# A change to a kernel

A Trainium2 kernel in Tile. Each change is traced through the code before it is run; then its result is given, and at the end why.

## The inputs

From the reference program:

~~~python
kernel_name = 'mk_adj_ffn_d1_adj_512_3b07e3'
def setup_inputs(seed: int = 0):
    np.random.seed(seed)
    _w = jnp.asarray
    def _rec_inputs():
        import jax
        import jax.numpy as jnp
        _gk = jax.random.key(seed)
        x = -0.0005207 + 1.001 * jax.random.normal(jax.random.fold_in(_gk, 1), (4096, 512), jnp.float32)
        _w = (1.0 + jnp.arange(4096, dtype=jnp.float32)) ** -0.5
        _w = _w / _w.mean()
        _pij = jnp.clip(0.00390625 * _w[:, None] * _w[None, :], 0.0, 1.0)
        _a = jax.random.uniform(jax.random.fold_in(_gk, 2), (4096, 4096)) < _pij
        _af = _a.astype(jnp.float32)
        adj = _af
        return x, adj
    x, adj = _rec_inputs()
    def _L0_gnn_setup():
        import jax, jax.numpy as jnp
        import numpy as np
        N = 4096
        INPUT_DIM = 512
        KEY_DIM = 64
        OUT_DIM = 512
        N_HEADS = 8
        IDENTITY_BIAS = 0.01
        MASK_VAL = 1e+16
        def _xavier(key, shape, gain=np.sqrt(2.0)):
            std = gain * np.sqrt(2.0 / (shape[-2] + shape[-1]))
            return jax.random.normal(key, shape, dtype=jnp.float32) * np.float32(std)
        key = jax.random.key(seed)
        kx, ka, kk, kq, kv, ko = jax.random.split(key, 6)
        node_matrix = jax.random.normal(kx, (N, INPUT_DIM), dtype=jnp.float32)
        adjacency_matrix = jax.random.bernoulli(ka, 0.01, (N, N)).astype(jnp.float32)
        Wks = _xavier(kk, (N_HEADS, INPUT_DIM, KEY_DIM))
        Wqs = _xavier(kq, (N_HEADS, INPUT_DIM, KEY_DIM))
        Wvs = _xavier(kv, (N_HEADS, INPUT_DIM, KEY_DIM))
        Wo = _xavier(ko, (N_HEADS, KEY_DIM, OUT_DIM))
        return {'node_matrix': node_matrix, 'adjacency_matrix': adjacency_matrix, 'Wks': Wks, 'Wqs': Wqs, 'Wvs': Wvs, 'Wo': Wo}
    _L0_gnn_all = _L0_gnn_setup()
    _L0_gnn_in = {k: v for k, v in _L0_gnn_all.items() if k in ('Wks', 'Wqs', 'Wvs', 'Wo', )}
    del _L0_gnn_all
    def _L0_ffn_setup():
        import jax, jax.numpy as jnp
        import numpy as np
        B, T, D = (4, 2048, 512)
        E, H, K = (8, 512, 2)
        key = jax.random.key(seed)
        ks = jax.random.split(key, 8)
        s_in = 1.0 / np.sqrt(D)
        s_h = 1.0 / np.sqrt(H)
        return {'x': jax.random.normal(ks[0], (B, T, D), dtype=jnp.float32), 'Wg': jax.random.uniform(ks[1], (D, E), jnp.float32, -s_in, s_in), 'bg': jax.random.uniform(ks[2], (E,), jnp.float32, -s_in, s_in), 'W1': jax.random.uniform(ks[3], (E, D, H), jnp.float32, -s_in, s_in), 'b1': jax.random.uniform(ks[4], (E, H), jnp.float32, -s_in, s_in), 'W2': jax.random.uniform(ks[5], (E, H, H), jnp.float32, -s_h, s_h), 'b2': jax.random.uniform(ks[6], (E, H), jnp.float32, -s_h, s_h)}
    _L0_ffn_all = _L0_ffn_setup()
    _L0_ffn_in = {k: v for k, v in _L0_ffn_all.items() if k in ('Wg', 'bg', 'W1', 'b1', 'W2', 'b2', )}
    del _L0_ffn_all
    return {
        "x": x,
        "adj": adj,
        "L0_gnn_Wks": _L0_gnn_in["Wks"],
        "L0_gnn_Wqs": _L0_gnn_in["Wqs"],
        "L0_gnn_Wvs": _L0_gnn_in["Wvs"],
        "L0_gnn_Wo": _L0_gnn_in["Wo"],
        "L0_ffn_Wg": _L0_ffn_in["Wg"],
        "L0_ffn_bg": _L0_ffn_in["bg"],
        "L0_ffn_W1": _L0_ffn_in["W1"],
        "L0_ffn_b1": _L0_ffn_in["b1"],
        "L0_ffn_W2": _L0_ffn_in["W2"],
        "L0_ffn_b2": _L0_ffn_in["b2"],
    }
~~~

## The kernel

This version passes the check below. Parts that the changes do not touch are left out, as marked.

~~~python
import math
from contextlib import ExitStack
import concourse.bass as bass
import concourse.tile as tile
from concourse import mybir
from concourse.bass import ts
from concourse.masks import make_identity
from concourse._compat import with_exitstack
F32 = mybir.dt.float32
BF16 = mybir.dt.bfloat16
I32 = mybir.dt.int32
AF = mybir.ActivationFunctionType
ALU = mybir.AluOpType
AX = mybir.AxisListType
PSUM = bass.MemoryType.PSUM
DRAM = bass.MemoryType.DRAM
P = 128
EPS = 1e-5
IDENTITY_BIAS = 0.01
MASK_VAL = 1e16
LISTED = [
    28, 20, 18, 16, 15, 14, 13, 13, 12, 12, 11, 11, 11, 10, 10, 10,
    10, 10, 9, 9, 9, 9, 9, 9, 9, 8, 8, 8, 8, 8, 8, 8,
]
@with_exitstack
def kernel_body(
    ctx: ExitStack,
    tc: tile.TileContext,
    x: bass.AP,
    adj: bass.AP,
    adjT: bass.AP,
    Wks: bass.AP,
    Wqs: bass.AP,
    Wvs: bass.AP,
    Wo: bass.AP,
    Wg: bass.AP,
    bg: bass.AP,
    W1: bass.AP,
    b1: bass.AP,
    W2: bass.AP,
    b2: bass.AP,
    out: bass.AP,
):
    nc = tc.nc
    N, D = x.shape
    H, KD = Wo.shape[0], Wo.shape[1]
    E, _, HID = W1.shape
    DC = D // P
    HC = HID // P
    NT = N // P
    TB = 512
    NTB = N // TB
    TPB = TB // P
    NP = H * KD // P
    KV = 2 * H * KD
    SP, PE = mybir.EngineType.SP, mybir.EngineType.PE
    DIAG = math.exp(IDENTITY_BIAS)
    LOW, HIGH = 1e-25, 1e37
    R = N + P
    NB = (2 * N + E * (P - 1)) // P
    W = D + 4
    listed = [min(n, NT) for n in LISTED]
    at = [sum(listed[:i]) for i in range(NT + 1)]
    const = ctx.enter_context(tc.tile_pool(name="const", bufs=1))
    dram = ctx.enter_context(tc.tile_pool(name="dram", bufs=1, space=DRAM))
    qT_d = dram.tile([P, NP, N], F32, name="qT_d")
    kT_d = dram.tile([P, NP, N], F32, name="kT_d")
    kv_d = dram.tile([N + 1, KV], F32, name="kv_d")
    xs_d = dram.tile([E * R + P, W], F32, name="xs_d")
    adjT_rows = adjT.rearrange("i k q -> (i k) q")
    ident = const.tile([P, P], F32, name="ident")
    make_identity(nc, ident)
    ones = const.tile([P, P], BF16, name="ones")
    nc.vector.memset(ones, 1.0)
    below = const.tile([P, P], BF16, name="below")
# ... lines 76 to 79 left out
    number = const.tile([P, 1], F32, name="number")
    nc.gpsimd.iota(number, pattern=[[0, 1]], base=0, channel_multiplier=1,
                   allow_small_or_imprecise_dtypes=True)
    key_of = const.tile([P, at[NT]], I32, name="key_of")
    mask_of = const.tile([P, at[NT]], I32, name="mask_of")
    longer = const.tile([P, NT], F32, name="longer")
    fine = const.tile([P, NT, 2], F32, name="fine")
    wo = const.tile([P, NP, D], F32, name="wo")
    Q4 = P // 4
    wg = const.tile([P, DC, Q4], F32, name="wg")
    nc.vector.memset(wg, 0.0)
    bg_sb = const.tile([P, E], F32, name="bg_sb")
    gather4 = const.tile([P, E], F32, name="gather4")
# ... lines 93 to 95 left out
    start_e = const.tile([P, E], F32, name="start_e")
    nc.gpsimd.iota(start_e, pattern=[[R, E]], base=0, channel_multiplier=0,
                   allow_small_or_imprecise_dtypes=True)
    before = const.tile([P, E, E], F32, name="before")
# ... lines 100 to 102 left out
    kth = const.tile([P, 2, E], F32, name="kth")
    nc.vector.memset(kth[:, 0], 0.0)
    nc.vector.memset(kth[:, 1], 1.0)
    ids = const.tile([P, NT], F32, name="ids")
    nc.gpsimd.iota(ids, pattern=[[P, NT]], base=0, channel_multiplier=1,
                   allow_small_or_imprecise_dtypes=True)
    count = const.tile([P, E], BF16, name="count")
    nc.vector.memset(count, 0.0)
    nth = const.tile([P, NB], F32, name="nth")
    nc.gpsimd.iota(nth, pattern=[[1, NB]], base=0, channel_multiplier=0,
                   allow_small_or_imprecise_dtypes=True)
    full = const.tile([P, NT], F32, name="full")
    nc.gpsimd.iota(full, pattern=[[P, NT]], base=0, channel_multiplier=0,
                   allow_small_or_imprecise_dtypes=True)
    first = const.tile([P, NB], F32, name="first")
    table = const.tile([1, 2 * NB + E], I32, name="table")
    redo = const.tile([1, 1], I32, name="redo")
    def mean_var(pool, mv, xin, name):
        stats = pool.tile([P, nc.vector.BN_STATS_DIM], F32, tag="stats", name=f"stats_{name}")
        nc.vector.bn_stats(stats, xin)
        nc.vector.bn_aggr(mv[:, :2], stats)
    def inverse_root(mv):
        m, v, r, t = (mv[:, :, j] for j in range(4))
        nc.vector.tensor_scalar_add(v, v, EPS)
        nc.vector.tensor_scalar(
            r.bitcast(I32), v.bitcast(I32), -0.5, float(0x5F3759DF), op0=ALU.mult, op1=ALU.add
        )
        for _ in range(3):
            nc.vector.scalar_tensor_tensor(t, r, -0.5, r, op0=ALU.mult, op1=ALU.mult)
            nc.vector.tensor_mul(t, t, v)
            nc.vector.scalar_tensor_tensor(r, t, 1.5, r, op0=ALU.add, op1=ALU.mult)
        nc.vector.scalar_tensor_tensor(t, m, -1.0, r, op0=ALU.mult, op1=ALU.mult)
    def normalize(dst, xin, mv):
        nc.scalar.activation(dst, xin, AF.Identity, bias=mv[:, 3:4], scale=mv[:, 2:3])
    def transposed(psum, dst, src, name, tag="pt"):
        pt = psum.tile([P, DC, P], F32, tag=tag, name=f"pt_{name}")
        for c in range(DC):
            nc.tensor.transpose(pt[:, c, :], src[:, ts(c, P)], ident)
        nc.scalar.copy(dst, pt)
    C = N // P
    G = 4
    NX = C + 3
    CHUNK = 14
    with tc.tile_pool(name="adjT", bufs=3) as ap, tc.tile_pool(
        name="wqkv", bufs=1
    ) as wp, tc.tile_pool(name="p1", bufs=3) as work, tc.tile_pool(
        name="p1b", bufs=2
    ) as block, tc.tile_pool(name="lists", bufs=2) as lp, tc.tile_pool(
        name="ps1t", bufs=2, space=PSUM
    ) as ps_t, tc.tile_pool(name="ps1", bufs=3, space=PSUM) as ps, tc.tile_pool(
        name="ps1a", bufs=1, space=PSUM
    ) as ps_a, tc.tile_pool(
        name="ps1l", bufs=2, space=PSUM
    ) as ps_l, tc.manual_schedule():
        w = {n: wp.tile([P, DC, H * KD], F32, name=f"w{n}") for n in "kvq"}
        xts = {}
        def load_x(i):
            xts[i] = work.tile([P, D], F32, tag="xt", bufs=6, name=f"xt_{i}")
            nc.sync.dma_start(out=xts[i], in_=x[ts(i, P), :])
        for i in range(TPB):
            load_x(i)
        for n, src, queue in (("k", Wks, nc.scalar), ("v", Wvs, nc.scalar), ("q", Wqs, nc.sync)):
            for c in range(DC):
                queue.dma_start(out=w[n][:, c], in_=src[ts(c, P), :])
        nc.sync.dma_start(
            out=wo, in_=Wo.rearrange("h k o -> (h k) o").rearrange("(c p) o -> p c o", p=P)
        )
        nc.sync.dma_start(out=wg[:, :, :E], in_=Wg.rearrange("(c p) e -> p c e", p=P))
        nc.sync.dma_start(out=bg_sb, in_=bg.partition_broadcast(P))
        one_f = lp.tile([P, NT], F32, bufs=1, name="one_f")
        nc.vector.memset(one_f, 1.0)
        step = lp.tile([P, P], BF16, bufs=1, name="step")
# ... lines 175 to 178 left out
        other = lp.tile([P, NT], F32, bufs=1, name="other")
        part = lp.tile([P, NT], F32, bufs=1, name="part")
# ... lines 181 to 188 left out
        slots = lp.tile([P, max(listed) * P], F32, bufs=1, name="slots")
        nc.gpsimd.iota(slots, pattern=[[1, max(listed) * P]], base=0, channel_multiplier=0,
                       allow_small_or_imprecise_dtypes=True)
        slot_of = lp.tile([P, NT], F32, bufs=1, name="slot_of")
        nc.gpsimd.iota(slot_of, pattern=[[P, NT]], base=P, channel_multiplier=1,
                       allow_small_or_imprecise_dtypes=True)
        room = lp.tile([P, NT], F32, bufs=1, name="room")
        for i in range(NT):
            nc.gpsimd.memset(room[:, i : i + 1], float(listed[i] * P))
        again_c = lp.tile([P, G, C], F32, bufs=1, name="again_c")
        zero = lp.tile([1, KV], F32, bufs=1, name="zero")
        def list_constants():
            nc.vector.tensor_sub(step, ident, step)
            nc.vector.tensor_mul(other, other, part)
            nc.vector.tensor_scalar(other, other, -1.0, 1.0, op0=ALU.mult, op1=ALU.add)
            nc.vector.memset(again_c, 1.0)
            nc.vector.memset(again_c[:, :, 0:1], 0.0)
            nc.vector.memset(zero, 0.0)
            nc.sync.dma_start(out=kv_d[N : N + 1, :], in_=zero)
        adj_in, flags, base, row_x, started, rows_of = {}, {}, {}, {}, {}, {}
        def load_adj(i):
            adj_in[i] = ap.tile([P, C, P], F32, tag="a", name=f"adjT_{i}")
            nc.sync.dma_start(out=adj_in[i], in_=adjT[i, :N].rearrange("(p c) q -> p c q", c=C))
        def neighbours(i):
            g, j = divmod(i, G)
            if j == 0:
                flags[g] = lp.tile([P, G, C], F32, tag="flags", name=f"flags_{g}")
            nc.vector.tensor_reduce(flags[g][:, j, :], adj_in.pop(i), axis=AX.X, op=ALU.max)
        def count_1(g):
            f = flags.pop(g)
            nc.vector.tensor_mul(
                f, f, other[:, ts(g, G)].unsqueeze(2).to_broadcast([P, G, C])
            )
            upto = lp.tile([P, G, C], F32, tag="upto", name=f"upto_{g}")
# ... lines 223 to 226 left out
            x_g = lp.tile([P, G, NX], BF16, tag="x", name=f"x_{g}")
            nc.vector.tensor_copy(x_g[:, :, :C], upto)
            row_x[g] = x_g
        def count_2(g):
            x_g = row_x[g]
            pb = ps_a.tile([P, 2, G], F32, tag="a", name=f"pb_{g}")
            nc.tensor.matmul(pb[:, 0], below, x_g[:, :, C - 1], start=True, stop=True)
            nc.tensor.matmul(pb[:, 1], ones, x_g[:, :, C - 1], start=True, stop=True)
            base[g] = pb
        def count_3(g):
            x_g, pb = row_x[g], base[g]
            b = lp.tile([P, G], F32, tag="base", name=f"base_{g}")
            nc.vector.tensor_copy(b, pb[:, 0])
            nc.vector.tensor_tensor(longer[:, ts(g, G)], pb[:, 1], room[:, ts(g, G)], op=ALU.is_gt)
            most = lp.tile([P, G, NT], F32, tag="most", name=f"most_{g}")
            nc.vector.tensor_tensor(
# ... lines 243 to 245 left out
            hi = lp.tile([P, G], F32, tag="hi", name=f"hi_{g}")
            nc.vector.tensor_reduce(hi, most, axis=AX.X, op=ALU.add)
            lo = lp.tile([P, G], F32, tag="lo", name=f"lo_{g}")
# ... lines 249 to 253 left out
        def steps(g):
            pd = ps_a.tile([P, G, NX], F32, tag="a", name=f"pd_{g}")
            nc.tensor.matmul(pd, step, row_x[g], start=True, stop=True)
            x_g = lp.tile([P, G, NX], BF16, tag="dx", name=f"dx_{g}")
            nc.scalar.copy(x_g, pd)
            row_x[g] = x_g
        def begun(i):
            g, j = divmod(i, G)
            n = listed[i] * P
            started[i] = lp.tile([P, n], BF16, tag="started", name=f"started_{i}")
            nc.gpsimd.tensor_scalar(
                started[i], slots[:, :n], base[g][:, j : j + 1], None, op0=ALU.is_ge
            )
        def chunks(i):
            return [(t0, min(CHUNK, listed[i] - t0)) for t0 in range(0, listed[i], CHUNK)]
        def list_rows(i, k):
            g, j = divmod(i, G)
            t0, m = chunks(i)[k]
            pr = ps_l.tile([P, CHUNK, NX], F32, tag="l", name=f"pr_{i}_{t0}")
            for t in range(m):
                nc.tensor.matmul(
                    pr[:, t, :], started[i][:, ts(t0 + t, P)], row_x[g][:, j, :],
                    start=True, stop=True,
                )
            rows_of[i, k] = pr
        def list_keys(i, k):
            t0, m = chunks(i)[k]
            pr = rows_of.pop((i, k))
            within = lp.tile([P, m], F32, tag="within", name=f"within_{i}_{t0}")
            nc.vector.scalar_tensor_tensor(
# ... lines 284 to 287 left out
            past = lp.tile([P, m, C], F32, tag="past", name=f"past_{i}_{t0}")
# ... lines 289 to 292 left out
            key = lp.tile([P, m], F32, tag="key", name=f"key_{i}_{t0}")
# ... lines 294 to 301 left out
        def tokens_1(i):
            b, t = divmod(i, TPB)
            if t == 0:
                mvs[b] = block.tile([P, TPB, 4], F32, tag="mv", name=f"mv_{b}")
            mean_var(work, mvs[b][:, t], xts[i], f"a{i}")
            if b == 0 and t == 0:
                inverse_root(mvs[b][:, :1])
            elif t == TPB - 1:
                inverse_root(mvs[b][:, int(b == 0) :])
        def tokens_2(i):
            b, t = divmod(i, TPB)
            xns[i] = work.tile([P, D], F32, tag="xn", name=f"xn_{i}")
            normalize(xns[i], xts.pop(i), mvs[b][:, t])
        def tokens_3(i):
            b, t = divmod(i, TPB)
            if t == 0:
                xTs[b] = block.tile([P, DC, TB], F32, tag="xT", name=f"xT_{b}")
            transposed(ps_t, xTs[b][:, :, ts(t, P)], xns.pop(i), f"a{i}")
        def lists_at(g, s):
            def rows(i):
                for k in range(len(chunks(i))):
                    list_rows(i, k)
                    if k:
                        list_keys(i, k - 1)
            def keys(i):
                list_keys(i, len(chunks(i)) - 1)
            i = g * G
            if s == 0:
                count_1(g)
                return [lambda: count_2(g)]
            if s == 1:
                count_3(g)
                begun(i)
                return [lambda: steps(g)]
            if s == 2:
                begun(i + 1)
                return []
            if s == 3:
                return [lambda: rows(i)]
            if s == 4:
                keys(i)
                begun(i + 2)
                return [lambda: rows(i + 1)]
            if s == 5:
                keys(i + 1)
                begun(i + 3)
                return [lambda: rows(i + 2)]
            if s == 6:
                keys(i + 2)
                return [lambda: rows(i + 3)]
            keys(i + 3)
            return []
        def project_kv(b, t):
            i = b * TPB + t
            row = work.tile([P, 2, H * KD], F32, tag="kv", name=f"kv_{i}")
            for s, n in enumerate("kv"):
                pv = ps.tile([P, H * KD], F32, tag="mm", name=f"p{n}_{i}")
                for c in range(DC):
                    nc.tensor.matmul(
                        pv, xTs[b][:, c, ts(t, P)], w[n][:, c, :],
                        start=(c == 0), stop=(c == DC - 1),
                    )
                nc.scalar.copy(row[:, s], pv)
            nc.sync.dma_start(out=kv_d[ts(i, P), :], in_=row.rearrange("p s d -> p (s d)"))
        def project_q(b, p, qT):
            pq = ps.tile([P, TB], F32, tag="mm", name=f"pq_{b}_{p}")
            for c in range(DC):
                nc.tensor.matmul(
                    pq, w["q"][:, c, ts(p, P)], xTs[b][:, c, :],
                    start=(c == 0), stop=(c == DC - 1),
                )
            nc.scalar.mul(qT[:, p, :], pq, KD ** -0.5)
# ... lines 374 to 386 left out
        for u in range(8 * NTB + 1):
# ... lines 388 to 395 left out
            if b < NTB:
# ... lines 397 to 405 left out
                else:
                    if s == 4:
                        qT = block.tile([P, NP, TB], F32, tag="qT", name=f"qT_{b}")
                    project_q(b, s - 4, qT)
                    if s == 7:
                        nc.sync.dma_start(out=qT_d[:, :, ts(b, TB)], in_=qT)
                if b + 1 < NTB and s >= 4:
                    tokens_3(nxt + s - 4)
            if u - 2 in load_at:
                neighbours(load_at[u - 2])
            for f in due:
                f()
    def gate_0(pt, row):
        for c in range(DC):
            nc.tensor.transpose(pt[:, c, :], row[:, ts(c, P)], ident)
    def gate_1(i, xT, psum, tag):
        pg = psum.tile([P, P], F32, tag=tag, name=f"pg_{i}")
        for c in range(DC):
            nc.tensor.matmul(
                pg[c * Q4 : (c + 1) * Q4], wg[:, c, :], xT[:, c, :], start=True, stop=True,
                tile_position=(0, c * Q4),
            )
        return pg
    def gate_2(i, pg, pool):
        l4 = pool.tile([P, P], F32, tag="l4", name=f"l4_{i}")
        nc.scalar.copy(l4, pg)
        return l4
    def gate_3(i, l4, psum, tag):
        pl = psum.tile([P, E], F32, tag=tag, name=f"pl_{i}")
        nc.tensor.matmul(pl, l4, gather4, start=True, stop=True)
        return pl
    def route_1(m, l, pool, name):
        own = l.unsqueeze(3).to_broadcast([P, m, E, E])
        other = l.unsqueeze(2).to_broadcast([P, m, E, E])
        ahead = pool.tile([P, m, E, E], F32, tag="ahead", name=f"ahead_{name}")
        nc.vector.tensor_tensor(ahead, other, own, op=ALU.is_gt)
        same = pool.tile([P, m, E, E], F32, tag="same", name=f"same_{name}")
        nc.vector.tensor_tensor(same, other, own, op=ALU.is_equal)
        nc.vector.tensor_mul(same, same, before.unsqueeze(1).to_broadcast([P, m, E, E]))
        nc.vector.tensor_add(ahead, ahead, same)
        rank = pool.tile([P, m, E], F32, tag="rank", name=f"rank_{name}")
        nc.vector.tensor_reduce(rank, ahead, axis=AX.X, op=ALU.add)
        chosen = pool.tile([P, m, E], BF16, tag="chosen", name=f"chosen_{name}")
        nc.vector.tensor_single_scalar(chosen, rank, 2.0, op=ALU.is_lt)
        counts = pool.tile([P, m, E], BF16, tag="counts", name=f"counts_{name}")
        nc.vector.tensor_copy(counts, count.unsqueeze(1).to_broadcast([P, m, E]))
        if m > 1:
            more = pool.tile([P, E], F32, tag="chosen_m", name=f"chosen_m_{name}")
# ... lines 454 to 460 left out
    def route_2(m, chosen, counts, psum, tag, name):
        pp = psum.tile([P, m, E], F32, tag=tag, name=f"pp_{name}")
        nc.tensor.matmul(pp, below, chosen, start=True, stop=False)
        for j in range(m - 1):
            nc.tensor.matmul(
                pp[:, j + 1 :], ones,
                chosen[:, j].unsqueeze(1).to_broadcast([P, m - 1 - j, E]),
                start=False, stop=False,
            )
        nc.tensor.matmul(pp, ones, counts, start=False, stop=True)
        return pp
    def route_3(m, l, rank, pp, rows, pool, name):
        place = pool.tile([P, m, E], F32, tag="place", name=f"place_{name}")
        nc.vector.tensor_add(place, pp, start_e.unsqueeze(1).to_broadcast([P, m, E]))
        is_k = pool.tile([P, m, 2, E], F32, tag="is_k", name=f"is_k_{name}")
        nc.vector.tensor_tensor(
            is_k, rank.unsqueeze(2).to_broadcast([P, m, 2, E]),
            kth.unsqueeze(1).to_broadcast([P, m, 2, E]), op=ALU.is_equal,
        )
        part = pool.tile([P, m, 2, E], F32, tag="part", name=f"part_{name}")
        top = pool.tile([P, m, 2], F32, tag="top", name=f"top_{name}")
        nc.vector.tensor_mul(part, is_k, l.unsqueeze(2).to_broadcast([P, m, 2, E]))
        nc.vector.tensor_reduce(top, part, axis=AX.X, op=ALU.add)
        slot = pool.tile([P, m, 2], F32, tag="slot", name=f"slot_{name}")
        nc.vector.tensor_mul(is_k, is_k, place.unsqueeze(2).to_broadcast([P, m, 2, E]))
        nc.vector.tensor_reduce(slot, is_k, axis=AX.X, op=ALU.add)
        slot_i = pool.tile([P, m, 2], I32, tag="slot_i", name=f"slot_i_{name}")
        nc.vector.tensor_copy(slot_i, slot)
        less = pool.tile([P, m], F32, tag="less", name=f"less_{name}")
        nc.vector.tensor_sub(less, top[:, :, 1], top[:, :, 0])
        nc.scalar.activation(less, less, AF.Exp)
        more = pool.tile([P, m], F32, tag="more", name=f"more_{name}")
        nc.vector.tensor_scalar_add(more, less, 1.0)
        nc.vector.reciprocal(more, more)
        nc.vector.tensor_mul(rows[:, :, D + 1], less, more)
        nc.vector.tensor_sub(rows[:, :, D + 2], more, rows[:, :, D + 1])
        nc.vector.tensor_copy(rows[:, :, D + 3], slot[:, :, 0])
        return slot_i
    scatters = []
    def route_4(rows, slot_i, j, k):
        s = nc.gpsimd.indirect_dma_start(
            out=xs_d, out_offset=bass.IndirectOffsetOnAxis(ap=slot_i[:, j, k : k + 1], axis=0),
            in_=rows[:, j, :], in_offset=None,
        )
        for t in scatters:
            tc.declare_no_dep(s.ins, t.ins, reason="other rows")
        scatters.append(s)
    why = "computed from counts that sum to 2 N"
    def finish_routing(pool, psum, blank):
        pn = psum.tile([P, E], F32, name="pn")
        nc.tensor.matmul(pn, ones, count, start=True, stop=True)
        many = pool.tile([P, E], F32, name="many")
        nc.vector.tensor_copy(many, pn)
        more = pool.tile([P, E, NT], F32, name="more")
# ... lines 515 to 518 left out
        tiles_e = pool.tile([P, E], F32, name="tiles_e")
        nc.vector.tensor_reduce(tiles_e, more, axis=AX.X, op=ALU.add)
        none = pool.tile([P, E], F32, name="none")
        nc.vector.memset(none, 0.0)
        upto = pool.tile([P, E], F32, name="upto_e")
# ... lines 524 to 526 left out
        past = pool.tile([P, NB, E], F32, name="past_e")
# ... lines 528 to 531 left out
        expert = pool.tile([P, NB], F32, name="expert")
# ... lines 533 to 546 left out
        nc.vector.tensor_add(first, first, number.to_broadcast([P, NB]))
        nc.sync.dma_start(out=xs_d[E * R : E * R + P, :], in_=blank)
        for e in range(E):
            last = nc.values_load(
                table[:, 2 * NB + e : 2 * NB + e + 1], engines=(SP,), min_val=e * R,
                max_val=e * R + N, skip_runtime_bounds_check_because=why,
            )
            s = nc.sync.dma_start(out=xs_d[bass.ds(last, P), :], in_=blank)
            for t in scatters:
                tc.declare_no_dep(s.ins, t.ins, reason="other rows")
            scatters.append(s)
    w1_cm = tc.tile_pool(name="w1", bufs=1)
    w1p = w1_cm.__enter__()
    w1 = w1p.tile([P, E, DC, HID], F32, name="w1")
    blank = w1p.tile([P, W], F32, name="blank")
    nc.vector.memset(blank, 0.0)
    nc.gpsimd.iota(blank[:, D : D + 1].bitcast(I32), pattern=[[0, 1]], base=N,
                   channel_multiplier=1)
    nc.sync.dma_start(out=out[N : N + P, :], in_=blank[:, :D])
    AHEAD = 9
    GROUPS = [4] * (NT // 4 - 1) + [2, 1, 1]
    with tc.tile_pool(name="kv", bufs=AHEAD + 1) as kvp, tc.tile_pool(
        name="p2", bufs=4
    ) as work, tc.tile_pool(name="p2a", bufs=2) as two, tc.tile_pool(
        name="p2o", bufs=1
    ) as single, tc.tile_pool(name="p3", bufs=2) as small, tc.tile_pool(
        name="ps_s", bufs=3, space=PSUM
    ) as ps_s, tc.tile_pool(name="ps_o", bufs=1, space=PSUM) as ps_o, tc.tile_pool(
        name="ps_k", bufs=1, space=PSUM
    ) as ps_k, tc.tile_pool(name="ps_e", bufs=2, space=PSUM) as ps_e:
        order = tc.manual_schedule()
        order.__enter__()
        ones32 = single.tile([P, Q4], F32, name="ones32")
        nc.vector.memset(ones32, 1.0)
        eye_d = single.tile([P, P], F32, name="eye_d")
        nc.vector.tensor_scalar_mul(eye_d, ident, DIAG)
        half_q = single.tile([P, 2, Q4], F32, name="half_q")
        nc.vector.memset(half_q, 0.0)
        spread = single.tile([P, NP, P], F32, name="spread")
        nc.vector.memset(spread, 0.0)
        for j in range(2):
            nc.vector.memset(half_q[:, j, j * Q4 // 2 : (j + 1) * Q4 // 2], 1.0)
        for p in range(NP):
            u, j = divmod(p, 2)
            for r in range(2):
                row = (2 * u + r) * Q4 + j * Q4 // 2
                nc.vector.tensor_copy(
                    spread[:, p, r * KD : (r + 1) * KD],
                    ident[:, row : row + 1].to_broadcast([P, KD]),
                )
        q_in, x_in, kv, mask, kT, es, po, acc = {}, {}, {}, {}, {}, {}, {}, {}
        items = [(i, c) for i in range(NT) for c in range(-1, listed[i])]
        group_of, groups = {}, []
        for m in GROUPS:
            i0 = sum(GROUPS[: len(groups)])
            groups.append((i0, m))
            for i in range(i0, i0 + m):
                group_of[i] = len(groups) - 1
        def load_q(i):
            q_in[i] = two.tile([P, NP, P], F32, tag="q", name=f"q_{i}")
            nc.sync.dma_start(out=q_in[i], in_=qT_d[:, :, ts(i, P)])
        def load_x(i):
            x_in[i] = two.tile([P, D], F32, tag="xt", name=f"xr_{i}")
            nc.sync.dma_start(out=x_in[i], in_=x[ts(i, P), :])
        def fetch(n):
            i, c = items[n]
            kv[n] = kvp.tile([P, KV], F32, tag="kv", name=f"kv_{i}_{c}")
            mask[n] = kvp.tile([P, P], F32, tag="mask", name=f"mask_{i}_{c}")
            if c < 0:
                nc.sync.dma_start(out=kv[n], in_=kv_d[ts(i, P), :])
                nc.sync.dma_start(out=mask[n], in_=adjT[i, ts(i, P), :])
                return
            s = slice(at[i] + c, at[i] + c + 1)
            for to, src, of in ((kv[n], kv_d, key_of), (mask[n], adjT_rows, mask_of)):
                nc.gpsimd.indirect_dma_start(
                    out=to, out_offset=None, in_=src,
                    in_offset=bass.IndirectOffsetOnAxis(ap=of[:, s], axis=0),
                )
                if waiting:
                    waiting.pop(0)()
        waiting = []
        def turn(n):
            kT[n] = work.tile([P, NP, P], F32, tag="kT", bufs=3, name=f"kT_{n}")
            pk = ps_k.tile([P, 2, TB], F32, tag="k", name=f"pk_{n}")
            for p in range(NP):
                for r in range(2):
                    half = slice(r * KD, (r + 1) * KD)
                    nc.tensor.transpose(
                        pk[:, r, ts(p, KD)], kv[n][half, ts(p, P)], ident[half, half]
                    )
            nc.scalar.copy(
                kT[n].rearrange("k p (r j) -> k r p j", r=2),
                pk[:, :, : NP * KD].rearrange("k r (p j) -> k r p j", p=NP),
            )
        def scores(n):
            i, c = items[n]
            s = [ps_s.tile([P, NP, P], F32, tag="s", name=f"s{r}_{i}_{c}") for r in range(2)]
            k = kT.pop(n)
            for p in range(NP):
                for r in range(2):
                    rows = slice(r * KD, (r + 1) * KD)
                    nc.tensor.matmul(
                        s[r][:, p, :], k[rows, p, :], q_in[i][rows, p, :],
                        start=True, stop=True,
                    )
            if c < 0:
                e = two.tile([P, 2 * NP, P], F32, tag="acc", name=f"acc_{i}")
                acc[i] = e
            else:
                e = work.tile([P, 2 * NP, P], F32, tag="e", name=f"e_{i}_{c}")
            for r in range(2):
                nc.scalar.activation(e[:, r * NP : (r + 1) * NP], s[r], AF.Exp)
            es[n] = e
        def masked(n):
            e, m = es[n], mask.pop(n)
            if items[n][1] < 0:
                nc.vector.tensor_max(m, m, eye_d)
            nc.vector.tensor_mul(e, e, m.unsqueeze(1).to_broadcast([P, 2 * NP, P]))
        def values(n):
            i, c = items[n]
            e = es.pop(n)
            if c < 0:
                po[i] = ps_o.tile([P, NP, P], F32, tag="o", name=f"po_{i}")
            v = kv.pop(n)[:, H * KD :]
            for p in range(NP):
                for r in range(2):
                    h = 2 * p + r
                    nc.tensor.matmul(
                        po[i][r * KD : (r + 1) * KD, p, :], v[:, ts(h, KD)], e[:, r * NP + p, :],
                        start=(c < 0 and p == 0), stop=(c == listed[i] - 1),
                        skip_group_check=True,
                    )
            if c >= 0:
                nc.vector.tensor_add(acc[i], acc[i], e)
        osb, sums, rinv, rb, py, mv, row, lg, x2T, l4 = ({} for _ in range(10))
        ranks, slots_i = {}, {}
        LAST = 6
        jobs = []
        first_of_step = []
        def piece(i, k):
            g = group_of[i]
            i0, m = groups[g]
            j = i - i0
            if k == 1:
                sums[i] = ps_e.tile([P, P], F32, tag="e", name=f"sums_{i}")
                a = acc.pop(i)
                for t in range(2):
                    for q in range(4):
                        u, r = divmod(q, 2)
                        nc.tensor.matmul(
                            sums[i][q * Q4 : (q + 1) * Q4], half_q[:, t],
                            a[:, r * NP + 2 * u + t, :], start=(t == 0), stop=(t == 1),
                            tile_position=(0, q * Q4), skip_group_check=True,
                        )
            if k == 2:
                rinv[i] = single.tile([P, P], F32, tag="rinv", name=f"rinv_{i}")
                nc.vector.reciprocal(rinv[i], sums[i])
                test = single.tile([P, P], F32, tag="test", name=f"test_{i}")
                nc.scalar.activation(test, sums.pop(i), AF.Copy, accum_out=fine[:, i, 0:1])
                load_x(i)
            if k == 3:
                rb[i] = ps_e.tile([P, NP, P], F32, tag="e", name=f"rb_{i}")
                for p in range(NP):
                    nc.tensor.matmul(rb[i][:, p], spread[:, p], rinv[i], start=True, stop=True)
                test = single.tile([P, P], F32, tag="test", name=f"test2_{i}")
                nc.scalar.activation(test, rinv.pop(i), AF.Copy, accum_out=fine[:, i, 1:2])
            if k == 4:
                nc.vector.tensor_mul(osb[i], osb[i], rb.pop(i))
            if k == 5:
                py[i] = ps_e.tile([P, D], F32, tag="e", name=f"py_{i}")
                o = osb.pop(i)
                for p in range(NP):
                    nc.tensor.matmul(
                        py[i], o[:, p, :], wo[:, p, :], start=(p == 0), stop=(p == NP - 1)
                    )
            if k == 6:
                if j == 0:
                    row[g] = small.tile([P, m, W], F32, tag="rows", name=f"rows_{g}")
                    lg[g] = small.tile([P, m, E], F32, tag="l", name=f"l_{g}")
                    mv[g] = small.tile([P, m, 4], F32, tag="mv", name=f"mv_{g}")
                    nc.vector.tensor_copy(
                        row[g][:, :, D].bitcast(I32), ids[:, i0 : i0 + m]
                    )
                y = row[g][:, j, :D] if m > 1 else x_in[i]
                nc.vector.tensor_add(y, x_in[i], py.pop(i))
                nc.sync.dma_start(out=out[ts(i, P), :], in_=y)
                mean_var(small, mv[g][:, j], y, f"b{i}")
                if j == m - 1:
                    jobs.extend(route(g))
                if m > 1:
                    x_in.pop(i)
        def route(g):
            i0, m = groups[g]
            def norm(j):
                y = row[g][:, j, :D]
                normalize(y, y if m > 1 else x_in.pop(i0), mv[g][:, j])
            def start():
                inverse_root(mv[g])
                return lambda: norm(0)
            def turn_x(j):
                pt = ps_e.tile([P, DC, P], F32, tag="e", name=f"pt_b{i0 + j}")
                gate_0(pt, row[g][:, j, :D])
                def then():
                    x2T[j] = single.tile([P, DC, P], F32, tag="x2T", name=f"x2T_{i0 + j}")
                    nc.scalar.copy(x2T[j], pt)
                return then
            def product(j):
                pg = gate_1(i0 + j, x2T.pop(j), ps_e, "e")
                def then():
                    l4[j] = gate_2(i0 + j, pg, single)
                return then
            def logits(j):
                pl = gate_3(i0 + j, l4.pop(j), ps_e, "e")
                def then():
                    nc.vector.tensor_add(lg[g][:, j], pl, bg_sb)
                    if j + 1 < m:
                        norm(j + 1)
                return then
            def rank():
                ranks[g] = route_1(m, lg[g], small, f"{g}")
            def place():
                r, chosen, counts = ranks.pop(g)
                pp = route_2(m, chosen, counts, ps_e, "e", f"{g}")
                def then():
                    slots_i[g] = route_3(m, lg.pop(g), r, pp, row[g], small, f"{g}")
                    for t in range(m):
                        for s in range(2):
                            waiting.append(lambda t=t, s=s: route_4(row[g], slots_i[g], t, s))
                return then
            todo = [start]
            for j in range(m):
                todo += [lambda j=j: turn_x(j), lambda j=j: product(j), lambda j=j: logits(j)]
            return todo + [rank, place]
        left = []
        def begin():
            while first_of_step:
                first_of_step.pop(0)()
        def later(n):
            busy = False
            for n0, i in left:
                piece(i, n - n0)
                busy = busy or n - n0 in (1, 3, 5)
            if jobs and not busy:
                then = jobs.pop(0)()
                if then:
                    first_of_step.append(then)
        load_q(0)
        for n in range(AHEAD):
            fetch(n)
        for n in range(3):
            turn(n)
        for n in range(2):
            scores(n)
            masked(n)
        loads = list(range(E))
        for n, (i, c) in enumerate(items):
            begin()
            if n + AHEAD < len(items):
                fetch(n + AHEAD)
            if c == 2 and i + 1 < NT:
                load_q(i + 1)
            if n >= 60 and n % 20 == 0 and loads:
                e = loads.pop(0)
                nc.sync.dma_start(out=w1[:, e], in_=W1[e].rearrange("(c p) f -> p c f", p=P))
            if c < 0 and i:
                osb[i - 1] = single.tile([P, NP, P], F32, tag="o", bufs=2, name=f"o_{i - 1}")
                nc.scalar.copy(osb[i - 1], po.pop(i - 1))
            if n + 3 < len(items):
                turn(n + 3)
            if n + 2 < len(items):
                scores(n + 2)
            values(n)
            later(n)
            if n + 2 < len(items):
                masked(n + 2)
            if c == listed[i] - 1:
                left.append((n, i))
        order.__exit__(None, None, None)
        osb[NT - 1] = single.tile([P, NP, P], F32, tag="o", bufs=2, name=f"o_{NT - 1}")
        nc.scalar.copy(osb[NT - 1], po.pop(NT - 1))
        n = len(items)
        while n <= len(items) + LAST or jobs or first_of_step:
            begin()
            later(n)
            while waiting:
                waiting.pop(0)()
            n += 1
        bad = small.tile([P, NT, 3], F32, name="bad")
        nc.vector.tensor_single_scalar(bad[:, :, 0], fine[:, :, 0], HIGH, op=ALU.is_lt)
        nc.vector.tensor_single_scalar(bad[:, :, 1], fine[:, :, 1], 1.0 / LOW, op=ALU.is_lt)
        nc.vector.tensor_single_scalar(bad[:, :, 2], longer, 0.5, op=ALU.is_lt)
        least = small.tile([P, 1], F32, name="least")
        nc.vector.tensor_reduce(least, bad, axis=AX.XY, op=ALU.min)
        nc.vector.tensor_single_scalar(least, least, 0.5, op=ALU.is_lt)
        pf = ps_e.tile([P, 1], F32, tag="e", name="pf")
        nc.tensor.matmul(pf[:1], least, ones32[:, :1], start=True, stop=True)
        nc.vector.tensor_copy(redo, pf[:1])
    w2_cm = tc.tile_pool(name="w2", bufs=1)
    w2p = w2_cm.__enter__()
    w2 = w2p.tile([P, E, HC, D], F32, name="w2")
    for e in range(E):
        nc.scalar.dma_start(out=w2[:, e], in_=W2[e].rearrange("(c p) f -> p c f", p=P))
    with tc.tile_pool(name="end", bufs=1) as pool, tc.tile_pool(
        name="ps_end", bufs=1, space=PSUM
    ) as psum:
        finish_routing(pool, psum, blank)
    again = nc.values_load(
        redo, min_val=0, max_val=P, skip_runtime_bounds_check_because="counts partitions"
    )
    with tc.If(again > 0):
        with tc.tile_pool(name="g0", bufs=1) as one, tc.tile_pool(
            name="g0t", bufs=1, space=PSUM
        ) as ps_t, tc.For_i(0, N, P) as t0:
            k = one.tile([P, D], F32, name="gkr")
            nc.sync.dma_start(out=k, in_=kv_d[bass.ds(t0, P), : H * KD])
            kt = one.tile([P, NP, P], F32, name="gkT")
            transposed(ps_t, kt, k, "gk")
            nc.sync.dma_start(out=kT_d[:, :, bass.ds(t0, P)], in_=kt)
        v_d = kv_d[:N, H * KD :].rearrange("(c p) d -> p c d", p=P)
        with tc.tile_pool(name="g1", bufs=1) as one, tc.tile_pool(
            name="g2", bufs=2
        ) as work, tc.tile_pool(name="gs", bufs=2, space=PSUM) as ps_s, tc.tile_pool(
            name="gt", bufs=2, space=PSUM
        ) as ps_t, tc.tile_pool(name="go", bufs=1, space=PSUM) as ps_o, tc.tile_pool(
            name="ge", bufs=1, space=PSUM
        ) as ps_e, tc.For_i(0, N, P) as t0:
            q = one.tile([P, NP, P], F32, name="gq")
            nc.sync.dma_start(out=q, in_=qT_d[:, :, bass.ds(t0, P)])
            xt = one.tile([P, D], F32, name="gx")
            nc.sync.dma_start(out=xt, in_=x[bass.ds(t0, P), :])
            po = ps_o.tile([P, H, KD], F32, name="gpo")
            rinv = one.tile([P, H], F32, name="grinv")
            for h in range(H):
                pr, r0 = divmod(h * KD, P)
                s = one.tile([P, N], F32, tag="gs", name=f"gs_{h}")
                nc.sync.dma_start(out=s, in_=adj[bass.ds(t0, P), :])
                d = s[:, bass.ds(t0, P)]
                nc.vector.tensor_max(d, d, ident)
# ... lines 885 to 889 left out
                for j in range(N // TB):
                    k = work.tile([P, TB], F32, tag="gk", name=f"gk_{h}_{j}")
                    nc.sync.dma_start(out=k, in_=kT_d[:, pr, ts(j, TB)])
                    pss = ps_s.tile([P, TB], F32, tag="s", name=f"gps_{h}_{j}")
                    nc.tensor.matmul(
# ... lines 895 to 897 left out
                    new = work.tile([P, 1], F32, tag=f"top{j}", name=f"gtop_{h}_{j}")
                    nc.vector.tensor_tensor_reduce(
                        out=s[:, ts(j, TB)], in0=pss, in1=s[:, ts(j, TB)], scale=1.0,
                        scalar=-3.0e38 if top is None else top,
                        op0=ALU.add, op1=ALU.max, accum_out=new,
                    )
                    top = new
                neg = work.tile([P, 1], F32, tag="neg", name=f"gneg_{h}")
                nc.vector.tensor_scalar_mul(neg, top, -1.0)
                total = work.tile([P, 1], F32, tag="total", name=f"gtotal_{h}")
                nc.scalar.activation(s, s, AF.Exp, bias=neg, accum_out=total)
                nc.vector.reciprocal(rinv[:, h : h + 1], total)
                for g in range(NT // TPB):
                    vh = work.tile([P, TPB, KD], F32, tag="gv", name=f"gv_{h}_{g}")
                    nc.sync.dma_start(out=vh, in_=v_d[:, ts(g, TPB), ts(h, KD)])
                    pt = ps_t.tile([P, TPB, P], F32, tag="t", name=f"gpt_{h}_{g}")
                    for j in range(TPB):
                        nc.tensor.transpose(pt[:, j, :], s[:, ts(g * TPB + j, P)], ident)
                    sT = work.tile([P, TPB, P], F32, tag="sT", name=f"gsT_{h}_{g}")
                    nc.vector.tensor_copy(sT, pt)
# ... lines 918 to 923 left out
            o = one.tile([P, H, KD], F32, name="go")
            nc.vector.tensor_mul(o, po, rinv.unsqueeze(2).to_broadcast([P, H, KD]))
            oT = one.tile([P, NP, P], F32, name="goT")
            transposed(ps_e, oT, o.rearrange("p h k -> p (h k)"), "go")
            py = ps_e.tile([P, D], F32, tag="y", name="gpy")
# ... lines 929 to 932 left out
            nc.vector.tensor_add(xt, xt, py)
            nc.sync.dma_start(out=out[bass.ds(t0, P), :], in_=xt)
        nc.vector.memset(count, 0.0)
        scatters.clear()
        with tc.tile_pool(name="g3", bufs=1) as one, tc.tile_pool(
            name="g3p", bufs=1, space=PSUM
        ) as psum:
            now = one.tile([P, 1], F32, name="gnow")
            nc.vector.tensor_copy(now, number)
            with tc.For_i(0, N, P) as t0:
                xt = one.tile([P, D], F32, name="gx2")
                nc.sync.dma_start(out=xt, in_=out[bass.ds(t0, P), :])
                rows = one.tile([P, 1, W], F32, name="grows")
                nc.vector.tensor_copy(rows[:, :, D].bitcast(I32), now)
                nc.vector.tensor_scalar_add(now, now, float(P))
                m = one.tile([P, 1, 4], F32, name="gmv")
# ... lines 949 to 951 left out
                xT = one.tile([P, DC, P], F32, name="gx2T")
                transposed(psum, xT, rows[:, 0, :D], "g", "a")
                lg4 = gate_2("g", gate_1("g", xT, psum, "b"), one)
                l = one.tile([P, 1, E], F32, name="gl")
# ... lines 956 to 959 left out
                for k in range(2):
                    scatters.clear()
                    route_4(rows, slot_i, 0, k)
            scatters.clear()
        with tc.tile_pool(name="g4", bufs=1) as pool, tc.tile_pool(
# ... lines 965 to 967 left out
    with tc.tile_pool(name="p4", bufs=2) as work, tc.tile_pool(
        name="ps_x", bufs=2, space=PSUM
    ) as ps_x, tc.tile_pool(name="ps_h", bufs=2, space=PSUM) as ps_h, tc.tile_pool(
        name="ps_t", bufs=2, space=PSUM
    ) as ps_t, tc.tile_pool(name="ps_y", bufs=2, space=PSUM) as ps_y:
        rows, es, xTs, bs, hs, hTs = {}, {}, {}, {}, {}, {}
        def fetch(b):
            e = nc.values_load(
                table[:, b : b + 1], engines=(SP, PE), min_val=0, max_val=E - 1,
                skip_runtime_bounds_check_because=why,
            )
            f = nc.values_load(
                table[:, NB + b : NB + b + 1], engines=(SP,), min_val=0, max_val=E * R,
                skip_runtime_bounds_check_because=why,
            )
            r = work.tile([P, W], F32, tag="row", bufs=5, name=f"r_{b}")
            nc.sync.dma_start(out=r, in_=xs_d[bass.ds(f, P), :])
            bb = work.tile([P, 2, D], F32, tag="bb", bufs=4, name=f"bb_{b}")
            nc.sync.dma_start(out=bb[:, 0], in_=b1[bass.ds(e, 1), :].partition_broadcast(P))
            nc.sync.dma_start(out=bb[:, 1], in_=b2[bass.ds(e, 1), :].partition_broadcast(P))
            rows[b], es[b], bs[b] = r, e, bb
        def turn(b):
            xT = work.tile([P, DC, P], F32, tag="xT", name=f"xT4_{b}")
            transposed(ps_x, xT, rows[b], f"e{b}")
            xTs[b] = xT
        def hidden(b):
            ph = ps_h.tile([P, HID], F32, tag="h", name=f"ph_{b}")
            for c in range(DC):
                nc.tensor.matmul(
                    ph, xTs[b][:, c, :], w1[:, bass.ds(es[b], 1), c, :],
                    start=(c == 0), stop=(c == DC - 1),
                )
            h = work.tile([P, HID], F32, tag="h", name=f"h_{b}")
            nc.vector.tensor_add(h, ph, bs[b][:, 0])
            nc.scalar.activation(h, h, AF.Gelu)
            hs[b] = h
        def turn_hidden(b):
            pt = ps_t.tile([P, HC, P], F32, tag="t", name=f"pht_{b}")
            for c in range(HC):
                nc.tensor.transpose(pt[:, c, :], hs[b][:, ts(c, P)], ident)
            hT = work.tile([P, HC, P], F32, tag="hT", name=f"hT_{b}")
            nc.vector.tensor_copy(hT, pt)
            hTs[b] = hT
        def second(b):
            r = rows[b]
            gate = work.tile([P, 2], F32, tag="gate", name=f"gate_{b}")
# ... lines 1014 to 1020 left out
            py = ps_y.tile([P, D], F32, tag="y", name=f"py_{b}")
# ... lines 1022 to 1026 left out
            y = work.tile([P, D], F32, tag="y", bufs=3, name=f"y_{b}")
# ... lines 1028 to 1052 left out
_INS = [
# ... lines 1054 to 1056 left out
SPARE = 128
_OUTS = [((4096 + SPARE, 512), "float32")]
def kernel(**inputs):
# ... lines 1060 to 1071 left out
    for name in _INS:
        a = _np.ascontiguousarray(inputs[name])
        arrays[f"in_{name}_dram"] = a
        args.append(
            nc.dram_tensor(
# ... lines 1077 to 1079 left out
    for i, (shape, dtype) in enumerate(_OUTS):
        dt = _mybir.dt.from_np(_np.dtype(dtype))
        args.append(nc.dram_tensor(f"out_{i}_dram", shape, dt, kind="ExternalOutput").ap())
# ... lines 1083 to 1087 left out
~~~

## The check

Each version is built for the chip and then run in the instruction-level simulator with its race detector on. The run must end, and the outputs must be finite and agree with the reference within bounds. A version can fail by a data race, a semaphore race, a deadlock, NaN or inf, wrong values, a read of memory that it has not written, or a refusal by the build. The simulator fills memory that was never written with NaN and refuses most reads of bytes that still belong to an earlier tile. Tile gives a tile its slot at its first write; tiles of one tag take their slots in the order in which the code first writes them, while other ready work may be reordered; a deadlock over slots is found when the kernel is built. The race detector takes semaphore waits and drains, with what follows from them, as order. Queue order serves between TensorE's matmuls and transposes, except in the row-tile case below; on another engine it does not order a compute instruction's write after an earlier compute instruction's read, whatever the distance. It also counts as data races, when nothing orders them, two engines on one PSUM bank and 32-partition quadrant, reads included; two matmuls from different row tiles of one tiling mode into one bank and quadrant; and two Pool instructions in which different Q7 cores both read or both write the same 16 partitions, the cores being counted from each operand's start partition. A wait on an engine's compute instruction covers its earlier compute instructions. Most reads of SBUF or PSUM bytes last written under another tensor's name are refused, padding included.

## Change 1, to the kernel above

~~~diff
--- before.py
+++ after.py
@@ -622,8 +622,8 @@
                     out=to, out_offset=None, in_=src,
                     in_offset=bass.IndirectOffsetOnAxis(ap=of[:, s], axis=0),
                 )
-                if waiting:
-                    waiting.pop(0)()
+            if waiting and n % 3 == 0:
+                waiting.pop(0)[1]()
         waiting = []
         def turn(n):
             kT[n] = work.tile([P, NP, P], F32, tag="kT", bufs=3, name=f"kT_{n}")
@@ -721,6 +721,8 @@
                     )
             if k == 6:
                 if j == 0:
+                    while waiting and waiting[0][0] < g - 1:
+                        waiting.pop(0)[1]()
                     row[g] = small.tile([P, m, W], F32, tag="rows", name=f"rows_{g}")
                     lg[g] = small.tile([P, m, E], F32, tag="l", name=f"l_{g}")
                     mv[g] = small.tile([P, m, 4], F32, tag="mv", name=f"mv_{g}")
@@ -771,7 +773,7 @@
                     slots_i[g] = route_3(m, lg.pop(g), r, pp, row[g], small, f"{g}")
                     for t in range(m):
                         for s in range(2):
-                            waiting.append(lambda t=t, s=s: route_4(row[g], slots_i[g], t, s))
+                            waiting.append((g, lambda t=t, s=s: route_4(row[g], slots_i[g], t, s)))
                 return then
             todo = [start]
             for j in range(m):
@@ -798,16 +800,16 @@
         for n in range(2):
             scores(n)
             masked(n)
-        loads = list(range(E))
+        loads = [(e, c) for e in range(E) for c in range(DC)]
         for n, (i, c) in enumerate(items):
             begin()
             if n + AHEAD < len(items):
                 fetch(n + AHEAD)
             if c == 2 and i + 1 < NT:
                 load_q(i + 1)
-            if n >= 60 and n % 20 == 0 and loads:
-                e = loads.pop(0)
-                nc.sync.dma_start(out=w1[:, e], in_=W1[e].rearrange("(c p) f -> p c f", p=P))
+            if n >= 60 and n % 8 == 0 and loads:
+                e, d = loads.pop(0)
+                nc.sync.dma_start(out=w1[:, e, d], in_=W1[e, ts(d, P), :])
             if c < 0 and i:
                 osb[i - 1] = single.tile([P, NP, P], F32, tag="o", bufs=2, name=f"o_{i - 1}")
                 nc.scalar.copy(osb[i - 1], po.pop(i - 1))
@@ -829,7 +831,7 @@
             begin()
             later(n)
             while waiting:
-                waiting.pop(0)()
+                waiting.pop(0)[1]()
             n += 1
         bad = small.tile([P, NT, 3], F32, name="bad")
         nc.vector.tensor_single_scalar(bad[:, :, 0], fine[:, :, 0], HIGH, op=ALU.is_lt)
~~~

### Trace

1. The hunks, in order.
   - `fetch`: the pop after each of the two gathers becomes one pop after both, only for `n % 3 == 0`. It touches the Pool queue, `xs_d`, and when `row[g]` and `slots_i[g]` are last read.
   - `piece`, `k == 6`, `j == 0`: a flush of entries with group below `g - 1`, ahead of the first write of tag "rows".
   - `place`: entries become `(g, lambda)`.
   - `loads`: 8 entries become E*DC = 32 pairs, taken at `n % 8 == 0`, each one a DMA to `w1[:, e, d]` from `W1[e, ts(d, P), :]`.
   - Tail loop: `waiting.pop(0)[1]()`.

2. Tuple form. `waiting` is filled only by `waiting.append((g, lambda ...))`. It is emptied in `fetch`, in `piece` and in the tail, and all three index `[1]`. The lambda binds `t` and `s` by default arguments and takes `g` from `route(g)`, so a flush inside `piece`, whose own `g` differs, still scatters its own group. `waiting = []` stands before the first call of `fetch`, and during the prologue the list is empty. No entry is called in the wrong form.

3. Rate of pops. After `place`, 4 tiles give 8 scatters. A fetched item with `c < 0` returns before the pop. For 9-item tiles, `c = -1` falls on one residue mod 9, hence one residue mod 3. A tile therefore gives 3 pops, or 2 where that residue is 0. Eight scatters need roughly 24 to 36 steps instead of 4. The list can thus hold entries when a later group starts.

4. Question: can `row[g]` take the slot of `row[g-2]` while scatters of g-2 are still unissued? Tag "rows" has `bufs=2` and the slot is taken at the first write, `nc.vector.tensor_copy(row[g][:, :, D]...)`. Just above it, `while waiting and waiting[0][0] < g - 1` issues everything of g-2 and older. Entries are appended in group order, so the head test cannot hide an older one. For g=2 the test is `< 1`, which empties group 0. What remains is whether `place(g-2)` has run by then, because otherwise its entries are not in the list.

5. Large groups. `route` gives 1 + 3m + 2 jobs, 15 for m=4. Steps with k of 1, 3 or 5 are busy. A 9-item tile leaves 6 free steps, so 15 jobs take about 21 steps. For the groups of 4, `row[g]` comes more than 36 steps after the jobs of g-2 were added, and a whole group more than that. Those flushes find every entry.

6. The tightest case is the end, with groups 7 = tiles 28 and 29, 8 = tile 30, 9 = tile 31. Let L be len(items). Tiles 25 to 31 have 9 items, so the last items are at L-37 (tile 27), L-28, L-19, L-10 and L-1.
   - Jobs of group 6 are added at L-31. Free steps are L-31, -30, -29, -28, -26, -24, -22, -21, -20, -19, -17, -15, -13, -12, -11. The fifteenth, `place`, is at L-11, and its `then` runs in `begin()` at L-10.
   - `row[8]` is first written at L-10+6 = L-4. The flush with g-1 = 7 issues group 6 there.
   - The last fetch is also at L-10 and pops at most one entry now. The unchanged rate would have popped two there, leaving six to the tail after `order.__exit__`. The new flush puts them ahead of the slot's next write, which is the safer order.

7. `row[9]` is written at L+5. Group 7 has 9 jobs, on free steps L-10, -8, -6, -4, -3, -2, -1, L+1 and L+3. Its `then` runs at L+4 and the tail's `while waiting` issues its scatters in that same step. The slot of group 7 is therefore free to be released before L+5.

8. Tag "slot_i" also has two buffers, and the scatters read it as offsets. `route_3` of g writes it after `row[g]` was created, hence after the flush of g-2. For g=8 the group 6 scatters went at L-4, while `place(8)` is in the tail. Neither `row[g]` nor `slots_i[g]` is written again between `route_3` and the scatter; the `norm` calls and `route_3`'s writes to columns D+1 to D+3 come before. A late scatter reads the same bytes.

9. Question: can a flush burst block Pool in a cycle? A flushed scatter waits on `route_3` of its own group, which is DVE and ScalarE work traced earlier. Pool's earlier gathers `fetch(n+9)` need the kv slot of item n-1, last read by `values(n-1)`, traced a step before. Every wait points backwards in the traced order, so there is no cycle.

10. Are scatters complete and ordered? The tail runs while `jobs or first_of_step` holds and drains `waiting` after each `begin()`, so all 2*32 calls are made before `finish_routing`. `scatters` still receives each call with the same `declare_no_dep`. Different slots go to different rows, so order among them does not matter. Parts of finish_routing are left out, and the diff leaves them alone.

11. w1 coverage. The listed counts sum to 363, so L = 363 + 32 = 395. Multiples of 8 from 64 to 392 number 42, against 32 loads, and the last is at 64 + 31*8 = 312. Every (e, d) is loaded.

12. w1 shapes. `w1[:, e, d]` is [128, 512] and `W1[e, ts(d, P), :]` is [128, 512]. The old "(c p) f -> p c f" places row c*128+p at partition p, chunk c, as the new one does. Each name in `hidden`, `w1[:, bass.ds(es[b], 1), c, :]`, is covered by those writes; Tile makes the read wait on them. The issuing engine stays SP, with 128 partitions and 2 KiB contiguous rows, far below the descriptor limit that the Trainium skill's page "DMA: Bandwidth & Descriptors" gives.

13. Names and space. The new `d` is a local of `kernel_body`. No printed closure reads an outer `d`, and the fallback assigns its own before use. The comprehension's `e` and `c` stay in its scope. No tile or pool grows.

14. Weighing. No fault was found. The riskiest access is the delayed scatter from a `row[g]` slot that two groups share. It is closed by `while waiting and waiting[0][0] < g - 1`, with `place(6)` done six steps ahead of `row[8]`. What is left is unseen behaviour of the builder with 32 w1 writers and bursts of scatters. The forecast is a pass.

Verdict before the run: it passes the check (chance of passing: 90 in 100).

### Result

The version passed the check.

## Why change 1 passed

A near version deadlocked:

~~~text
DeadlockException: Deadlock detected!
Tile rows_2_6725 (needed by I-6728, InstTensorCopy from kernel.py::724) is waiting for a slot of tag 'rows' of pool 'p3' (bufs=2); all of that tag's slots are held by rows_0_3231, rows_1_4928.
Tile pt_b6_6783 (needed by I-6784, InstMatmult from kernel.py::417) is waiting for a slot of tag 'e' of pool 'ps_e' (bufs=2); all of that tag's slots are held by pl_5_6734, py_8_6678.
[cut]
~~~

From that version to this one:

~~~diff
--- before.py
+++ after.py
@@ -19,5 +19,8 @@
 IDENTITY_BIAS = 0.01
 MASK_VAL = 1e16
-LISTED = [8]*32
+LISTED = [
+    28, 20, 18, 16, 15, 14, 13, 13, 12, 12, 11, 11, 11, 10, 10, 10,
+    10, 10, 9, 9, 9, 9, 9, 9, 9, 8, 8, 8, 8, 8, 8, 8,
+]
 @with_exitstack
 def kernel_body(
@@ -620,6 +623,6 @@
                     in_offset=bass.IndirectOffsetOnAxis(ap=of[:, s], axis=0),
                 )
-            if waiting and n % 4 == 0:
-                waiting.pop(0)()
+            if waiting and n % 3 == 0:
+                waiting.pop(0)[1]()
         waiting = []
         def turn(n):
@@ -719,4 +722,6 @@
             if k == 6:
                 if j == 0:
+                    while waiting and waiting[0][0] < g - 1:
+                        waiting.pop(0)[1]()
                     row[g] = small.tile([P, m, W], F32, tag="rows", name=f"rows_{g}")
                     lg[g] = small.tile([P, m, E], F32, tag="l", name=f"l_{g}")
@@ -769,5 +774,5 @@
                     for t in range(m):
                         for s in range(2):
-                            waiting.append(lambda t=t, s=s: route_4(row[g], slots_i[g], t, s))
+                            waiting.append((g, lambda t=t, s=s: route_4(row[g], slots_i[g], t, s)))
                 return then
             todo = [start]
@@ -827,5 +832,5 @@
             later(n)
             while waiting:
-                waiting.pop(0)()
+                waiting.pop(0)[1]()
             n += 1
         bad = small.tile([P, NT, 3], F32, name="bad")
~~~

The fragile place is reuse of a "rows" slot (`bufs=2`): `row[g]` needs every scatter of group g-2 to be done. Now at most one scatter is popped per fetch with `n % 3 == 0`. `while waiting and waiting[0][0] < g - 1` issues the leftovers before the first write of `row[g]`, and the group number in each entry makes that test possible.

The near version had no flush, popped at `n % 4 == 0`, and had nine items in every tile. Recounted, group 0 queues its scatters at step 62 and pops at fetches 76, 80, 84, 88, 92, 96, 100 and 104. `row[2]` is due at step 86, after fetch 95, so three remain. The last two of them, at fetches 100 and 104, are traced behind gathers from fetch 98 on, which need kv slots freed by `values(88)` and later, TensorE work traced after the transposes into pt_b6 at step 87. The message shows rows_2 waiting while rows_0 and rows_1 hold the slots. It also shows pt_b6 waiting on pl_5 and py_8, whose Vector readers likely stand behind the blocked copy. That closes the cycle.

The kernel before the change popped after each gather, so eight scatters needed about four fetches. The longer `LISTED` also gives group 0 more time. Which difference alone suffices was not run. The rule is the message's: a tile waits while all slots of its tag are held.

On a chip. No chip run of this version is shown, and a pass in the simulator leaves that open.

The trace in hindsight. The forecast was right. Step 4 decided it with the flush before the slot's first write; steps 5 and 6 showed that the entries exist by then, and step 9 that the flush waits only on earlier work. Step 5 is false in "a whole group more than that": `row[6]` comes 50 steps after the jobs of group 4 were added (tiles 20 to 24, ten items each). That is more than 36 but not a further group; the conclusion stands, as 15 jobs need about 21 steps. The recounts of 395 items, of `place(6)` at L-11 and `row[8]` at L-4, and of the 32 w1 loads ending at 312 hold. Step 10 noted left-out lines of `finish_routing`. The pass settles, for the build and simulator only, the doubt about 32 w1 writers and bursts of scatters.

To carry over. When deferred readers of a rotating tile are issued more slowly, count whether all of them are traced before that slot's next first write, and check whether those left over stand behind gathers that need later work.
